# Conditioned RMS-norm GEGLU feed-forward with int8 activations, ternary down weights, residual

A Trainium2 kernel in raw Bass, and a series of changes to it. Each change is traced through the code, then its result is given.

The kernel walks 64 tiles of 128 tokens as 16 units of four, with the first unit unrolled on each engine, the last on all but gpsimd, and the rest in a `Fori` loop. From tile 1 on, gpsimd scales the transposed input and splits it into high and low fp32r parts, the tensor engine sums three products per output into `p_gate` and `p_val`, the scalar engine applies Gelu, and the vector engine forms `h` and quantises it. The sync engine transposes the bf16 integers into `q_t` by DMA, and the tensor engine multiplies them by ternary weights into a `p_y` bank three tiles later, with other free banks used for the last tiles. The vector engine then scales the sum, adds `x_all` and hands `y_sb` to the store. Counting semaphores order the hand-overs, most of them compared with a threshold computed from the tile or unit index.

## The reference

~~~python
import numpy as np
import jax
import jax.numpy as jnp
def _softmax(x, axis=-1):
    return jax.nn.softmax(x, axis=axis)
def _gelu(x):
    return jax.nn.gelu(x, approximate=True)
def _silu(x):
    return jax.nn.silu(x)
def _sigmoid(x):
    return jax.nn.sigmoid(x)
def _layernorm(x, axis=-1, eps=1e-05):
    m = jnp.mean(x, axis=axis, keepdims=True)
    v = jnp.var(x, axis=axis, keepdims=True)
    return (x - m) / jnp.sqrt(v + eps)
def _scatter_add(tgt, idx, src, axis=0):
    return tgt.at[idx].add(src)
def _segment_sum(src, seg, n):
    return jax.ops.segment_sum(src, seg, n)
kernel_name = 'mk_cond_seq_d1_seqx_r4_389f8b'
def setup_inputs(seed: int=0):
    np.random.seed(seed)
    _w = jnp.asarray
    def _rec_inputs():
        import jax
        import jax.numpy as jnp
        _rk = jax.random.key(seed)
        x = -0.0003929 + 0.9999 * jax.random.normal(jax.random.fold_in(_rk, 1), (32, 256, 256), jnp.float32)
        _lenS = 256 - jax.random.randint(jax.random.fold_in(_rk, 7), (32,), 0, max(1, 256 // 4) + 1, jnp.int32)
        _lenS2 = 256 - jax.random.randint(jax.random.fold_in(_rk, 8), (32,), 0, max(1, 256 // 4) + 1, jnp.int32)
        cond_256 = -0.0209273 + 1.04763 * jax.random.normal(jax.random.fold_in(_rk, 11), (32, 64), jnp.float32)
        return (x, cond_256)
    x, cond_256 = _rec_inputs()
    def _L0_cond_setup():
        import jax, jax.numpy as jnp
        import numpy as np
        EPS = 1e-06
        def act_quant(x):
            scale = 127.0 / jnp.clip(jnp.max(jnp.abs(x), axis=-1, keepdims=True), 1e-05, None)
            return jnp.clip(jnp.round(x * scale), -128.0, 127.0) / scale
        def weight_quant(w):
            scale = 1.0 / jnp.clip(jnp.mean(jnp.abs(w)), 1e-05, None)
            return jnp.clip(jnp.round(w * scale), -1.0, 1.0) / scale
        key = jax.random.key(seed)
        k0, k1, k2, k3, k4 = jax.random.split(key, 5)
        B, S, D, FF, C = (4, 1024, 256, 1024, 64)
        return {'x': jax.random.normal(k0, (B, S, D), jnp.float32), 'cond': jax.random.normal(k1, (B, C), jnp.float32), 'norm_w': jax.random.normal(k2, (D, C), jnp.float32) * 0.02, 'up_w': jax.random.normal(k3, (2 * FF, D), jnp.float32) * 0.02, 'down_w': jax.random.normal(k4, (D, FF), jnp.float32) * 0.02}
    _L0_cond_all = _L0_cond_setup()
    _L0_cond_in = {k: v for k, v in _L0_cond_all.items() if k in ('norm_w', 'up_w', 'down_w')}
    del _L0_cond_all
    return {'x': x, 'cond_256': cond_256, 'L0_cond_norm_w': _L0_cond_in['norm_w'], 'L0_cond_up_w': _L0_cond_in['up_w'], 'L0_cond_down_w': _L0_cond_in['down_w']}
def reference(x, cond_256, L0_cond_norm_w, L0_cond_up_w, L0_cond_down_w):
    import jax
    import jax.numpy as jnp
    def _L0_cond_ref(x, cond, norm_w, up_w, down_w):
        import jax, jax.numpy as jnp
        import numpy as np
        EPS = 1e-06
        def act_quant(x):
            scale = 127.0 / jnp.clip(jnp.max(jnp.abs(x), axis=-1, keepdims=True), 1e-05, None)
            return jnp.clip(jnp.round(x * scale), -128.0, 127.0) / scale
        def weight_quant(w):
            scale = 1.0 / jnp.clip(jnp.mean(jnp.abs(w)), 1e-05, None)
            return jnp.clip(jnp.round(w * scale), -1.0, 1.0) / scale
        scale = cond @ norm_w.T + 1.0
        ms = jnp.mean(x * x, axis=-1, keepdims=True)
        h = x * (scale[:, None, :] * jax.lax.rsqrt(ms + EPS))
        u = h @ up_w.T
        val, gate = jnp.split(u, 2, axis=-1)
        h = val * jax.nn.gelu(gate, approximate=False)
        hq = h + jax.lax.stop_gradient(act_quant(h) - h)
        wq = down_w + jax.lax.stop_gradient(weight_quant(down_w) - down_w)
        y = hq @ wq.T
        return y + x
    x = _L0_cond_ref(x, cond_256, L0_cond_norm_w, L0_cond_up_w, L0_cond_down_w)
    return x
_drawn_inputs = setup_inputs
def setup_inputs(seed=0):
    import zlib
    import numpy as np
    out = dict(_drawn_inputs(seed))
    spreads = {}
    factors = {'cond_256': 8.0, 'L0_cond_norm_w': 8.0}
    for name, (base, spread) in spreads.items():
        noise = np.random.default_rng([zlib.crc32(name.encode()), seed]).standard_normal(out[name].shape)
        drawn = base * np.exp(spread * noise) if base else spread * noise
        out[name] = jnp.asarray(drawn.astype(out[name].dtype))
    for name, factor in factors.items():
        out[name] = (out[name] * factor).astype(out[name].dtype)
    return out
~~~

## The kernel

This version passes the check below.

~~~python
from contextlib import ExitStack
import concourse.bass as bass
from concourse import mybir
P = 128
def build(nc, x, x_t, cond_t, norm_w_t, up_w_t, down_w_t, out):
    fp32, fp32r, bf16, i16 = mybir.dt.float32, mybir.dt.float32r, mybir.dt.bfloat16, mybir.dt.int16
    ALU, ACT, AX = mybir.AluOpType, mybir.ActivationFunctionType, mybir.AxisListType
    B, _, _, D = x.shape
    D = x.shape[3]
    TPB = x.shape[2]
    C = cond_t.shape[0]
    KD = D // P
    NP = up_w_t.shape[0]
    W = up_w_t.shape[4]
    FF = NP * W
    KF = FF // P
    TILES = B * TPB
    UNIT = 4
    UNITS = TILES // UNIT
    RMS_EPS = 1e-6
    CLIP = 1e-5
    ROUND = 1.5 * 2.0 ** 23
    LAG = 3
    ctx = ExitStack()
    with ctx:
        def sb(name, shape, dt):
            return ctx.enter_context(nc.sbuf_tensor(name, shape, dt))
        def ps(name, shape, dt):
            return ctx.enter_context(nc.psum_tensor(name, shape, dt))
        def sem(name):
            return ctx.enter_context(nc.semaphore(name))
        up_raw = sb("up_raw", [P, NP * 2, KD, W], fp32)
        up_hi = sb("up_hi", [P, NP * 2, KD, W], fp32r)
        up_lo = sb("up_lo", [P, NP * 2, KD, W], fp32r)
        down_raw = sb("down_raw", [P, KF, D], fp32)
        down_tmp = sb("down_tmp", [P, KF, D], fp32)
        down_t = sb("down_t", [P, KF, D], bf16)
        cond_sb = sb("cond_sb", [C, B], fp32)
        norm_sb = sb("norm_sb", [C, D], fp32)
        scale_t = sb("scale_t", [P, KD, B], fp32)
        ones = sb("ones", [P, P], fp32)
        minus_half = sb("minus_half", [P, 1], fp32)
        rms_eps = sb("rms_eps", [P, 1], fp32)
        abs_sum = sb("abs_sum", [P, 1], fp32)
        mean_abs = sb("mean_abs", [P, 1], fp32)
        down_scale = sb("down_scale", [P, 1], fp32)
        x_all = sb("x_all", [P, B, TPB, D], fp32)
        xt_in = [sb(f"xt_in{i}", [P, KD, TPB, P], fp32) for i in range(2)]
        scaled = [sb(f"scaled{i}", [P, KD, P], fp32) for i in range(2)]
        a_hi = [sb(f"a_hi{i}", [P, KD, P], fp32r) for i in range(2)]
        a_lo = [sb(f"a_lo{i}", [P, KD, P], fp32r) for i in range(2)]
        squares = [sb(f"squares{i}", [P, D], fp32) for i in range(2)]
        mean_sq = sb("mean_sq", [P, UNIT], fp32)
        mean_sq_eps = sb("mean_sq_eps", [P, UNIT], fp32)
        rstd = sb("rstd", [P, UNIT], fp32)
        gelu = [sb(f"gelu{i}", [P, W], fp32) for i in range(NP)]
        h = [sb(f"h{i}", [P, FF], fp32) for i in range(2)]
        h_max = sb("h_max", [P, UNIT], fp32)
        q_step = sb("q_step", [P, UNIT], fp32)
        q_scale = sb("q_scale", [P, UNIT], fp32)
        y_scale = sb("y_scale", [P, 2 * UNIT], fp32)
        q_rounded = [sb(f"q_rounded{i}", [P, FF], fp32) for i in range(2)]
        q = [sb(f"q{i}", [P, FF], bf16) for i in range(2)]
        q_t = [sb(f"q_t{i}", [P, KF, P], bf16) for i in range(2 * UNIT)]
        y_sb = [sb(f"y_sb{i}", [P, TPB, D], fp32) for i in range(4)]
        p_gate = [ps(f"p_gate{i}", [P, W], fp32) for i in range(NP)]
        p_val = [ps(f"p_val{i}", [P, W], fp32) for i in range(NP)]
        p_y = [ps(f"p_y{i}", [P, 512], fp32) for i in range(4)]
        TAIL = TILES - UNIT - LAG
        p_tail = [p_y[1], p_y[0], p_y[2], p_y[3], p_gate[0], p_val[0], p_gate[1]]
        def y_bank(u, j):
            static = isinstance(u, int) and UNIT * u + j >= TAIL
            return p_tail[UNIT * u + j - TAIL] if static else p_y[j % 2]
        up_in = [sem(f"up_in{i}") for i in range(NP * 2 * KD)]
        down_in = sem("down_in")
        cond_in = sem("cond_in")
        norm_in = sem("norm_in")
        xt_landed = [sem(f"xt_landed{i}") for i in range(2)]
        x_landed = [sem(f"x_landed{i}") for i in range(2)]
        stored = [sem(f"stored{i}") for i in range(4)]
        consts_ready = sem("consts_ready")
        pool_step = sem("pool_step")
        dve_step = sem("dve_step")
        scale_done = sem("scale_done")
        scale_ready = sem("scale_ready")
        up_hi_ready = sem("up_hi_ready")
        up_lo_ready = sem("up_lo_ready")
        abs_ready = sem("abs_ready")
        total_done = sem("total_done")
        ternary_step = sem("ternary_step")
        down_ready = sem("down_ready")
        y_scale_ready = sem("y_scale_ready")
        first_a_ready = sem("first_a_ready")
        a_ready = sem("a_ready")
        a_hi_ready = sem("a_hi_ready")
        squares_done = sem("squares_done")
        rstd_ready = sem("rstd_ready")
        gate_done = sem("gate_done")
        val_done = sem("val_done")
        gelu_done = sem("gelu_done")
        h_done = sem("h_done")
        q_rounded_ready = sem("q_rounded_ready")
        q_ready = sem("q_ready")
        qt_landed = [sem(f"qt_landed{i}") for i in range(2 * UNIT)]
        y_done = sem("y_done")
        y_ready = sem("y_ready")
        def slot(u, j):
            return (j + UNIT, 1) if isinstance(u, int) and u == UNITS - 1 else (j, u + 1)
        def y_slot(u, i):
            return i + 2 if isinstance(u, int) and u == UNITS - 1 else i
        def units(eng, body, last=None):
            body(0, True)
            with eng.Fori(1, UNITS) as u:
                body(u, False)
        block = ctx.enter_context(nc.Block())
        @block.sync
        def _(sp):
            def load_xt(u, i):
                sp.dma_start(xt_in[i][:, :, :, :], x_t[bass.ds(2 * u + i, 1)]).then_inc(xt_landed[i], 16)
            def load_x(u, i):
                b = 2 * u + i
                sp.dma_start(x_all[:, bass.ds(b, 1), :, :],
                             x[bass.ds(b, 1)].rearrange("b p j d -> p b j d")).then_inc(x_landed[i], 16)
            def store(u, i):
                b = 2 * u + i
                n = y_slot(u, i)
                sp.wait_ge(y_ready, UNIT * u + TPB * i + TPB)
                sp.dma_start(out[bass.ds(b, 1)].rearrange("b p j d -> p b j d"),
                             y_sb[n][:, :, :].rearrange("p (b j) d -> p b j d", b=1)).then_inc(stored[n], 16)
            tiles = sp.alloc_register("tiles")
            def transpose(u, j):
                count = UNIT * u + j + 1
                if not isinstance(u, int):
                    sp.reg_mov(tiles, count)
                    count = tiles
                sp.wait_ge(q_ready, 1)
                sp.wait_ge(q_ready, count)
                n, _ = slot(u, j)
                sp.dma_start_transpose(q_t[n][:, :, :], q[j % 2][:, :]).then_inc(qt_landed[n], 16)
            def load_up(c):
                for k in range(KD):
                    sp.dma_start(up_raw[:, c, k, :], up_w_t[c // 2, c % 2, :, k, :]).then_inc(up_in[c * KD + k], 16)
            sp.dma_start(cond_sb[:, :], cond_t).then_inc(cond_in, 16)
            sp.dma_start(norm_sb[:, :], norm_w_t).then_inc(norm_in, 16)
            load_xt(0, 0)
            load_up(0)
            load_up(1)
            load_up(2)
            load_x(0, 0)
            load_up(3)
            sp.dma_start(down_raw[:, :, :], down_w_t).then_inc(down_in, 16)
            load_xt(0, 1)
            load_x(0, 1)
            def unit(u, first, last):
                for j in range(UNIT):
                    i = j // TPB
                    if j >= 1:
                        transpose(u, j - 1)
                    elif not first:
                        transpose(u - 1, UNIT - 1)
                    if j % TPB == 0 and not first and not last:
                        store(u - 1, i)
                    if j % TPB == TPB - 1 and not last:
                        if first:
                            sp.wait_ge(first_a_ready, 1)
                        sp.wait_ge(a_ready, UNIT * u + j)
                        sp.wait_ge(squares_done, UNIT * u + j)
                        load_xt(u + 1, i)
                        load_x(u + 1, i)
            unit(0, True, False)
            with sp.Fori(1, UNITS - 1) as u:
                unit(u, False, False)
            unit(UNITS - 1, False, True)
            transpose(UNITS - 1, UNIT - 1)
            for u in (UNITS - 2, UNITS - 1):
                for i in range(2):
                    store(u, i)
            for i in range(2):
                sp.wait_ge(stored[i], 16 * UNITS)
                sp.wait_ge(stored[i + 2], 16)
        @block.gpsimd
        def _(pool):
            pool.memset(ones[:, :], 1.0).then_inc(consts_ready, 1)
            pool.memset(minus_half[:, :], -0.5).then_inc(pool_step, 1)
            pool.memset(rms_eps[:, :], RMS_EPS).then_inc(pool_step, 1)
            pool.wait_ge(pool_step, 2)
            pool.wait_ge(scale_ready, 1)
            BEFORE, PER_TILE = 2, 3
            def tile(u, j, first):
                i, half, s = j // TPB, j % TPB, j % 2
                t = UNIT * u + j
                step = BEFORE + 1 + PER_TILE * (t - 1)
                b = 2 * u + i
                if half == 0:
                    pool.wait_ge(xt_landed[i], 16 * (u + 1))
                if not (first and j < 2):
                    pool.wait_ge(val_done, NP * (t - 1))
                scale = scale_t[:, :, bass.ds(b, 1)].to_broadcast([P, KD, P])
                def mean():
                    pool.wait_ge(squares_done, t + 1)
                    pool.tensor_tensor(mean_sq_eps[:, j:j + 1], mean_sq[:, j:j + 1], rms_eps[:, :],
                                       ALU.add).then_inc(pool_step, 1)
                def product():
                    pool.tensor_tensor(scaled[s][:, :, :], xt_in[i][:, :, half, :], scale,
                                       ALU.mult).then_inc(pool_step, 1)
                    pool.tensor_tensor(a_hi[s][:, :, :], xt_in[i][:, :, half, :], scale,
                                       ALU.mult).then_inc(pool_step, 1)
                def low_part():
                    pool.tensor_tensor(a_lo[s][:, :, :], scaled[s][:, :, :], a_hi[s][:, :, :].bitcast(fp32),
                                       ALU.subtract).then_inc(a_ready, 1)
                if first and j == 0:
                    mean()
                    pool.wait_ge(pool_step, BEFORE + 1)
                elif first:
                    product()
                    pool.wait_ge(pool_step, step + 2)
                    low_part()
                    mean()
                    pool.wait_ge(pool_step, step + 3)
                else:
                    mean()
                    product()
                    pool.wait_ge(pool_step, step + 3)
                    low_part()
                pool.tensor_tensor(rstd[:, j:j + 1], mean_sq_eps[:, j:j + 1], minus_half[:, :],
                                   ALU.pow).then_inc(rstd_ready, 1)
            def unit(u, first):
                for j in range(UNIT):
                    tile(u, j, first)
            units(pool, unit)
        @block.scalar
        def _(act):
            def square(u, j, first=False):
                if not (first and j < 2):
                    act.wait_ge(squares_done, UNIT * u + j - 1)
                i = j // TPB
                if j % TPB == 0:
                    act.wait_ge(x_landed[i], 16 * (u + 1))
                b = 2 * u + i
                act.activation(squares[j % 2][:, :], x_all[:, bass.ds(b, 1), j % TPB, :].rearrange("p b d -> p (b d)"), ACT.Square,
                               scale=D ** -0.5, accum_out=mean_sq[:, j:j + 1]).then_inc(squares_done, 1)
            def integers(u, j, first):
                t = UNIT * u + j
                act.wait_ge(q_rounded_ready, t + 1)
                if not (first and j < 2):
                    before = (u, j - 2) if j >= 2 else (u - 1, j - 2 + UNIT)
                    n, count = slot(*before)
                    act.wait_ge(qt_landed[n], 16 * count)
                act.activation(q[j % 2][:, :], q_rounded[j % 2][:, :], ACT.Copy, bias=-ROUND).then_inc(q_ready, 1)
            act.preload_act_table(ACT.Gelu)
            for c in range(NP * 2):
                for k in range(KD):
                    act.wait_ge(up_in[c * KD + k], 16)
                    act.activation(up_hi[:, c, k, :], up_raw[:, c, k, :], ACT.Copy).then_inc(up_hi_ready, 1)
                if c == 2:
                    square(0, 0, True)
            square(0, 1, True)
            def unit(u, first, last=False):
                for j in range(UNIT):
                    t = UNIT * u + j
                    act.wait_ge(rstd_ready, t + 1)
                    for c in range(NP):
                        act.wait_ge(gate_done, NP * t + c + 1)
                        if not (first and j == 0):
                            act.wait_ge(h_done, NP * (t - 1) + c + 1)
                        act.activation(gelu[c][:, :], p_gate[c][:, :], ACT.Gelu,
                                       scale=rstd[:, j:j + 1]).then_inc(gelu_done, 1)
                        if c == 0 and j >= 1:
                            integers(u, j - 1, first)
                        elif c == 0 and not first:
                            integers(u - 1, UNIT - 1, False)
                    if first and j == 0:
                        act.wait_ge(down_in, 16)
                        act.activation(down_tmp[:, :, :], down_raw[:, :, :], ACT.Abs,
                                       accum_out=abs_sum[:, :]).then_inc(abs_ready, 1)
                    if j + 2 < UNIT:
                        square(u, j + 2)
                    elif not last:
                        square(u + 1, j + 2 - UNIT)
            unit(0, True)
            with act.Fori(1, UNITS - 1) as u:
                unit(u, False)
            unit(UNITS - 1, False, last=True)
            integers(UNITS - 1, UNIT - 1, False)
        @block.vector
        def _(dve):
            for i in range(2):
                dve.sem_inc(stored[i], 16)
            dve.wait_ge(scale_done, 1)
            nc.vector.tensor_scalar(scale_t[:, :, :], p_y[0][:, 0:KD * B].rearrange("p (k b) -> p k b", k=KD),
                                    1.0, None, ALU.add).then_inc(scale_ready, 1)
            dve.wait_ge(xt_landed[0], 16)
            dve.wait_ge(scale_ready, 1)
            for k in range(KD):
                last = nc.vector.tensor_scalar(a_hi[0][:, k, :], xt_in[0][:, k, 0, :], scale_t[:, k, 0:1], None,
                                               ALU.mult)
            last.then_inc(a_hi_ready, 1)
            dve.wait_ge(a_hi_ready, 1)
            for k in range(KD):
                last = nc.vector.scalar_tensor_tensor(a_lo[0][:, k, :], xt_in[0][:, k, 0, :], scale_t[:, k, 0:1],
                                                      a_hi[0][:, k, :].bitcast(fp32),
                                                      op0=ALU.mult, op1=ALU.subtract)
            last.then_inc(first_a_ready, 1)
            for c in range(NP * 2 * KD):
                dve.wait_ge(up_hi_ready, c + 1)
                cols = (slice(None), c // KD, c % KD, slice(None))
                nc.vector.tensor_tensor(up_lo[cols], up_raw[cols], up_hi[cols].bitcast(fp32),
                                        ALU.subtract).then_inc(up_lo_ready, 1)
            def ternary(stage):
                if stage == 0:
                    dve.wait_ge(total_done, 1)
                    nc.vector.tensor_scalar(mean_abs[:, :], p_y[1][:, 0:1], 1.0 / (FF * D), CLIP,
                                            ALU.mult, ALU.max).then_inc(ternary_step, 1)
                    dve.wait_ge(ternary_step, 1)
                    nc.vector.reciprocal(down_scale[:, :], mean_abs[:, :]).then_inc(ternary_step, 1)
                    dve.wait_ge(ternary_step, 2)
                    nc.vector.tensor_scalar(down_tmp[:, :, :], down_raw[:, :, :], down_scale[:, 0:1], ROUND,
                                            ALU.mult, ALU.add).then_inc(ternary_step, 1)
                if stage == 1:
                    dve.wait_ge(ternary_step, 3)
                    nc.vector.tensor_scalar(down_tmp[:, :, :], down_tmp[:, :, :], ROUND, 1.0,
                                            ALU.subtract, ALU.min).then_inc(ternary_step, 1)
                if stage == 2:
                    dve.wait_ge(ternary_step, 4)
                    nc.vector.tensor_scalar(down_t[:, :, :], down_tmp[:, :, :], -1.0, None,
                                            ALU.max).then_inc(down_ready, 1)
            PER_TILE = 3
            def finish(u, j):
                i, half = j // TPB, j % TPB
                t = UNIT * u + j
                dve.wait_ge(y_done, t + 1)
                dve.wait_ge(y_scale_ready, t + 1)
                n, m = y_slot(u, i), slot(u, j)[0]
                if half == 0 and n == i:
                    dve.wait_ge(stored[i], 16 * (u + 1))
                nc.vector.scalar_tensor_tensor(y_sb[n][:, half, :], y_bank(u, j)[:, 0:D], y_scale[:, m:m + 1],
                                               x_all[:, bass.ds(2 * u + i, 1), half, :].rearrange("p b d -> p (b d)"),
                                               op0=ALU.mult, op1=ALU.add).then_inc(y_ready, 1)
            def unit(u, first, last=False):
                for j in range(UNIT):
                    t, s = UNIT * u + j, j % 2
                    step = PER_TILE * t
                    dve.wait_ge(rstd_ready, t + 1)
                    for c in range(NP):
                        dve.wait_ge(val_done, NP * t + c + 1)
                        dve.wait_ge(gelu_done, NP * t + c + 1)
                        nc.vector.scalar_tensor_tensor(h[s][:, c * W:(c + 1) * W], p_val[c][:, :],
                                                       rstd[:, j:j + 1], gelu[c][:, :],
                                                       op0=ALU.mult, op1=ALU.mult).then_inc(h_done, 1)
                        if first and j == 1 and c == 0:
                            ternary(1)
                        if c == 0 and not last:
                            if j >= LAG:
                                finish(u, j - LAG)
                            elif not first:
                                finish(u - 1, j - LAG + UNIT)
                    dve.wait_ge(h_done, NP * (t + 1))
                    nc.vector.tensor_reduce(h_max[:, j:j + 1], h[s][:, :], axis=AX.X, op=ALU.max,
                                            apply_absolute_value=True).then_inc(dve_step, 1)
                    dve.wait_ge(dve_step, step + 1)
                    nc.vector.tensor_scalar(q_step[:, j:j + 1], h_max[:, j:j + 1], CLIP, 1.0 / 127.0,
                                            ALU.max, ALU.mult).then_inc(dve_step, 1)
                    dve.wait_ge(dve_step, step + 2)
                    nc.vector.reciprocal(q_scale[:, j:j + 1], q_step[:, j:j + 1]).then_inc(dve_step, 1)
                    if not (first and j < 2):
                        dve.wait_ge(q_ready, t - 1)
                    dve.wait_ge(dve_step, step + 3)
                    nc.vector.tensor_scalar(q_rounded[s][:, :], h[s][:, :], q_scale[:, j:j + 1], ROUND,
                                            ALU.mult, ALU.add).then_inc(q_rounded_ready, 1)
                    if first and j == 0:
                        ternary(0)
                    if first and j == 1:
                        ternary(2)
                    m = slot(u, j)[0]
                    nc.vector.tensor_scalar(y_scale[:, m:m + 1], q_step[:, j:j + 1], mean_abs[:, 0:1], None,
                                            ALU.mult).then_inc(y_scale_ready, 1)
            unit(0, True)
            with dve.Fori(1, UNITS - 1) as u:
                unit(u, False)
            unit(UNITS - 1, False, last=True)
            for t in range(TILES - UNIT - LAG, TILES):
                finish(t // UNIT, t % UNIT)
        @block.tensor
        def _(pe):
            pe.wait_ge(cond_in, 16)
            pe.wait_ge(norm_in, 16)
            for k in range(KD):
                last = nc.tensor.matmul(p_y[0][:, k * B:(k + 1) * B], norm_sb[:, k * P:(k + 1) * P], cond_sb[:, :],
                                        start=True, stop=True)
            last.then_inc(scale_done, 1)
            def up(u, j, c, first):
                s = j % 2
                t = UNIT * u + j
                if c == 0:
                    if first and j == 0:
                        pe.wait_ge(first_a_ready, 1)
                    else:
                        pe.wait_ge(a_ready, t)
                for which, bank, done, read in ((0, p_gate[c], gate_done, gelu_done), (1, p_val[c], val_done, h_done)):
                    col = 2 * c + which
                    if not (first and j == 0):
                        pe.wait_ge(read, NP * (t - 1) + c + 1)
                    products = [(a_lo[s], up_hi, up_hi_ready), (a_hi[s], up_lo, up_lo_ready), (a_hi[s], up_hi, None)]
                    for n, (a, w, part) in enumerate(products):
                        for k in range(KD):
                            if first and j == 0 and part is not None:
                                pe.wait_ge(part, col * KD + k + 1)
                            last = nc.tensor.matmul(bank[:, :], a[:, k, :], w[:, col, k, :],
                                                    start=(n == 0 and k == 0),
                                                    stop=(n == len(products) - 1 and k == KD - 1))
                    last.then_inc(done, 1)
            def down(u, j, first):
                t = UNIT * u + j
                n, count = slot(u, j)
                pe.wait_ge(qt_landed[n], 16 * count)
                bank = y_bank(u, j)
                if bank in p_gate:
                    pe.wait_ge(gelu_done, NP * (TILES - 1) + p_gate.index(bank) + 1)
                elif bank in p_val:
                    pe.wait_ge(h_done, NP * (TILES - 1) + p_val.index(bank) + 1)
                elif bank in p_y[:2] and not (first and j < 2):
                    pe.wait_ge(y_ready, t - 1)
                if first and j == 0:
                    pe.wait_ge(down_ready, 1)
                for k in range(KF):
                    last = nc.tensor.matmul(bank[:, 0:D], q_t[n][:, k, :], down_t[:, k, :],
                                            start=(k == 0), stop=(k == KF - 1))
                last.then_inc(y_done, 1)
            def unit(u, first, last=False):
                for j in range(UNIT):
                    up(u, j, 0, first)
                    if last:
                        pass
                    elif j >= LAG:
                        down(u, j - LAG, first)
                    elif not first:
                        down(u - 1, j - LAG + UNIT, False)
                    if first and j == 1:
                        pe.wait_ge(consts_ready, 1)
                        pe.wait_ge(abs_ready, 1)
                        nc.tensor.matmul(p_y[1][:, 0:1], ones[:, :], abs_sum[:, :], start=True,
                                         stop=True).then_inc(total_done, 1)
                    up(u, j, 1, first)
            unit(0, True)
            with pe.Fori(1, UNITS - 1) as u:
                unit(u, False)
            unit(UNITS - 1, False, last=True)
            for t in range(TILES - UNIT - LAG, TILES):
                down(t // UNIT, t % UNIT, False)
def kernel(x, cond_256, L0_cond_norm_w, L0_cond_up_w, L0_cond_down_w):
    import numpy as np
    import concourse.bacc as bacc
    from concourse.bass_utils import run_bass_kernel_spmd
    B, S, D = x.shape
    KD, TPB = D // P, S // P
    FF = L0_cond_down_w.shape[1]
    W = 512
    tokens = np.ascontiguousarray(x).reshape(B, P, TPB, D)
    laid = {
        "x": tokens,
        "x_t": np.ascontiguousarray(tokens.reshape(B, P, TPB, KD, P).transpose(0, 4, 3, 2, 1)),
        "cond_t": np.ascontiguousarray(np.asarray(cond_256).T),
        "norm_w_t": np.ascontiguousarray(np.asarray(L0_cond_norm_w).T),
        "up_w_t": np.ascontiguousarray(
            np.asarray(L0_cond_up_w).reshape(2, FF // W, W, KD, P)[::-1].transpose(1, 0, 4, 3, 2)),
        "down_w_t": np.ascontiguousarray(np.asarray(L0_cond_down_w).reshape(D, FF // P, P).transpose(2, 1, 0)),
    }
    nc = bacc.Bacc("TRN2", target_bir_lowering=False, num_devices=1)
    args = [nc.dram_tensor(name, a.shape, mybir.dt.from_np(a.dtype), kind="ExternalInput").ap()
            for name, a in laid.items()]
    out = nc.dram_tensor("out", (B, P, TPB, D), mybir.dt.float32, kind="ExternalOutput").ap()
    build(nc, *args, out)
    r = run_bass_kernel_spmd(nc, [laid], core_ids=[0])
    return r.results[0]["out"].reshape(B, S, D)
~~~

## The check

Each version is built for the chip and then run in the instruction-level simulator with its race detector on. The run must end, and the outputs must be finite and agree with the reference within bounds. A version can fail by a data race (a PSUM bank conflict among them), a semaphore race, a deadlock, NaN or inf, wrong values, a read of memory that it has not written, or a refusal by the build. The simulator fills memory that was never written with NaN and refuses most reads of bytes that still belong to an earlier tile.

## Change 1, to the kernel above

~~~diff
--- before.py
+++ after.py
@@ -436,7 +436,6 @@
                     elif not first:
                         down(u - 1, j - LAG + UNIT, False)
                     if first and j == 1:
-                        pe.wait_ge(consts_ready, 1)
                         pe.wait_ge(abs_ready, 1)
                         nc.tensor.matmul(p_y[1][:, 0:1], ones[:, :], abs_sum[:, :], start=True,
                                          stop=True).then_inc(total_done, 1)
~~~

The change removes the tensor engine's wait on `consts_ready` before the matmul that reads `ones` and `abs_sum` into `p_y[1]`. Two things are to be checked: whether the waits on `a_ready` and `abs_ready` that the tensor engine still passes order the memset of `ones` before that matmul, and whether the `pool_step` wait on gpsimd implies that the earlier memset of `ones` has completed.

For tile 1, `up(0, 1, 0, True)` reaches `pe.wait_ge(a_ready, t)` with `t` = 1. Tile 0 on gpsimd runs only `mean()` and the power into `rstd`, so the first `a_ready` increment is `low_part()` of tile 1. `abs_ready` comes from the Abs activation, which the scalar engine issues after `act.wait_ge(rstd_ready, t + 1)` with `t` = 0; the first `rstd_ready` increment is gpsimd's power for tile 0. Both gpsimd instructions stand behind `pool.wait_ge(pool_step, 2)`, so either wait on the tensor engine carries that line with it.

Ahead of that line only the memsets of `minus_half` and `rms_eps` increment `pool_step`, by 1 each, so 2 needs both complete. The memset of `ones` is in front of them. The Trainium skill's "GPSIMD Engine Reference" has each core start the next Pool instruction once its own share of the previous one is finished, and counts completion when all eight cores' writes have landed. Every core has therefore written its share of `ones` before the matmul reads it.

Verdict: it passes the check.

Result: the version passed the check.

## Change 2, to the kernel above

~~~diff
--- before.py
+++ after.py
@@ -20,6 +20,7 @@
     RMS_EPS = 1e-6
     CLIP = 1e-5
     ROUND = 1.5 * 2.0 ** 23
+    WARM = (6, 8)
     LAG = 3
     ctx = ExitStack()
     with ctx:
@@ -382,12 +383,18 @@
                 finish(t // UNIT, t % UNIT)
         @block.tensor
         def _(pe):
+            def warm(n):
+                for _ in range(n):
+                    nc.tensor.matmul(p_val[1][:, 0:P], ones[:, :], ones[:, :], start=True, stop=True)
+            pe.wait_ge(consts_ready, 1)
+            warm(WARM[0])
             pe.wait_ge(cond_in, 16)
             pe.wait_ge(norm_in, 16)
             for k in range(KD):
                 last = nc.tensor.matmul(p_y[0][:, k * B:(k + 1) * B], norm_sb[:, k * P:(k + 1) * P], cond_sb[:, :],
                                         start=True, stop=True)
             last.then_inc(scale_done, 1)
+            warm(WARM[1])
             def up(u, j, c, first):
                 s = j % 2
                 t = UNIT * u + j
~~~

The change adds matmuls of `ones` by `ones` into `p_val[1]` before and after the scale matmuls, behind a new `consts_ready` wait at the head of the tensor stream. Two things are to be checked: whether `consts_ready` is incremented without gpsimd first needing `scale_ready`, and whether the first `up` group on `p_val[1]` replaces the warm results before `h` is computed from that bank.

`pool.memset(ones[:, :], 1.0).then_inc(consts_ready, 1)` is gpsimd's first instruction and has no wait in front of it. `pool.wait_ge(scale_ready, 1)` comes after all three memsets. The chain runs from the memset to `consts_ready`, the scale matmuls, `scale_done`, the vector engine's `scale_ready`, and then gpsimd's tiles. No link leads back to the memset, so the head wait passes, and both operands of every warm matmul are written.

The 14 warm matmuls write columns 0:128 of `p_val[1]` and increment nothing. That bank is not `p_y[0]`, which the vector engine reads for `scale_t`. In `up(0, 0, 1, True)` six matmuls write all 512 columns of `p_val[1]`, the first with `start=(n == 0 and k == 0)` true. By the Trainium skill's "PSUM — Partial Sum Buffer" such a first matmul overwrites, and matmul writes land in issue order. The vector engine reads the bank after `val_done` reaches 2, an increment carried by the last of those six, so `h` holds no warm sum.

Verdict: it passes the check.

Result: the version passed the check.

## Change 3, on top of change 2

~~~diff
--- before.py
+++ after.py
@@ -394,7 +394,6 @@
                 last = nc.tensor.matmul(p_y[0][:, k * B:(k + 1) * B], norm_sb[:, k * P:(k + 1) * P], cond_sb[:, :],
                                         start=True, stop=True)
             last.then_inc(scale_done, 1)
-            warm(WARM[1])
             def up(u, j, c, first):
                 s = j % 2
                 t = UNIT * u + j
@@ -443,7 +442,6 @@
                     elif not first:
                         down(u - 1, j - LAG + UNIT, False)
                     if first and j == 1:
-                        pe.wait_ge(consts_ready, 1)
                         pe.wait_ge(abs_ready, 1)
                         nc.tensor.matmul(p_y[1][:, 0:1], ones[:, :], abs_sum[:, :], start=True,
                                          stop=True).then_inc(total_done, 1)
~~~

The change removes the second group of warm matmuls, after `scale_done`, and the tensor engine's later `consts_ready` wait before the matmul into `p_y[1]`. Two things are to be checked: whether the `consts_ready` wait at the head of the tensor stream covers the later read of `ones`, and whether the first `up` group on `p_val[1]` is correct without `warm(WARM[1])` ahead of it.

The tensor stream still begins with `pe.wait_ge(consts_ready, 1)`, and `consts_ready` is incremented by the memset of `ones` itself when that memset completes. No other line writes `ones`. The six matmuls of `warm(WARM[0])`, the scale matmuls, tile 0's two `up` calls and `up(0, 1, 0, True)` follow in the same stream, and only then the matmul into `p_y[1][:, 0:1]`. Its left operand is therefore covered by the head wait, and `abs_sum` by the `abs_ready` wait that stays.

`warm(WARM[0])` leaves sums in columns 0:128 of `p_val[1]`, and columns 128:512 have not been written. `up(0, 0, 1, True)` then issues three products times `KD` = 2 matmuls to `bank[:, :]`, all 512 columns, with `start` true on the first. That matmul replaces the old contents and gives every column a value, and the other five add to it. Matmuls complete in program order, and the vector engine waits for `val_done` of 2, carried by the sixth. The removed group supplied no data and no increment, so `h` is unchanged.

Verdict: it passes the check.

Result: the version passed the check.

## Change 4, to the kernel above

~~~diff
--- before.py
+++ after.py
@@ -56,6 +56,7 @@
         gelu = [sb(f"gelu{i}", [P, W], fp32) for i in range(NP)]
         h = [sb(f"h{i}", [P, FF], fp32) for i in range(2)]
         h_max = sb("h_max", [P, UNIT], fp32)
+        last_max = sb("last_max", [P, 3], fp32)
         q_step = sb("q_step", [P, UNIT], fp32)
         q_scale = sb("q_scale", [P, UNIT], fp32)
         y_scale = sb("y_scale", [P, 2 * UNIT], fp32)
@@ -67,7 +68,10 @@
         p_val = [ps(f"p_val{i}", [P, W], fp32) for i in range(NP)]
         p_y = [ps(f"p_y{i}", [P, 512], fp32) for i in range(4)]
         TAIL = TILES - UNIT - LAG
-        p_tail = [p_y[1], p_y[0], p_y[2], p_y[3], p_gate[0], p_val[0], p_gate[1]]
+        p_tail = [p_y[1], p_y[0], p_y[2], p_y[3], p_gate[0], p_val[0], p_y[1]]
+        p_last = [p_gate[1][:, :].bitcast(bf16), p_val[1][:, :].bitcast(bf16)]
+        HALF = FF // 2
+        LAST_AT = TILES - 3
         def y_bank(u, j):
             static = isinstance(u, int) and UNIT * u + j >= TAIL
             return p_tail[UNIT * u + j - TAIL] if static else p_y[j % 2]
~~~

The change moves the last tile's output bank in `p_tail` from `p_gate[1]` to `p_y[1]`, and declares `last_max`, `p_last`, `HALF` and `LAST_AT`, which nothing uses yet. Two things are to be checked: whether the `y_ready` wait in `down` holds the last tile until `finish` has read the earlier tail tile in `p_y[1]`, and whether the `bitcast(bf16)` views in `p_last` build without touching PSUM.

`TAIL` is 64 - 4 - 3 = 57, so `p_tail` serves tiles 57 to 63 and `p_y[1]` now holds tiles 57 and 63. For tile 63, `down` finds the bank in `p_y[:2]` with `first` false and executes `pe.wait_ge(y_ready, t - 1)`, a wait for 62. `finish` increments `y_ready` once per tile in order, so 62 means tiles 0 to 61 have been read out, tile 57 among them; its read alone would give 58. The 62nd increment needs `y_done` of 62, set by `down` of tile 61, which the tensor engine issues before tiles 62 and 63. The wait is met without tile 63, and `finish` reads it through the same `y_bank`.

`p_gate[1]` and `p_val[1]` are 512 fp32 columns, 2048 bytes, which a bf16 view names as 1024 contiguous elements in the same bank. `p_last` stores two such views; no instruction takes either as an operand. `last_max` adds 12 bytes per partition to buffers of about 199,000, below the 208 KiB usable, and has no reader.

Verdict: it passes the check.

Result: the version passed the check.
